# A change to a kernel

A Trainium2 kernel in raw Bass. Each change is traced through the code before it is run; then its result is given, and at the end why.

## The inputs

From the reference program:

~~~python
kernel_name = 'mk_gnn_preln_d2_gnn_r8_71c7cb'
~~~

The reference program's inputs, by name, type and shape:

~~~text
x: float32 [1024, 512]
src: int32 [16384]
dst: int32 [16384]
L0_gnn_Wq: float32 [512, 512]
L0_gnn_bq: float32 [512]
L0_gnn_Wk: float32 [512, 512]
L0_gnn_bk: float32 [512]
L0_gnn_Wv: float32 [512, 512]
L0_gnn_bv: float32 [512]
L1_gnn_W1: float32 [512, 512]
L1_gnn_b1: float32 [512]
L1_gnn_gamma: float32 [512]
L1_gnn_beta: float32 [512]
L1_gnn_W2: float32 [512, 512]
L1_gnn_b2: float32 [512]
~~~

## The kernel

This version passes the check below. Parts that the changes do not touch are left out, as marked.

~~~python
from contextlib import ExitStack
import concourse.bass as bass
from concourse import mybir
P = 128
N = 1024
D = 512
E = 16384
NT = N // P
KC = D // P
NCH = E // P
HALF = 512
WIN = 64
NW = N // WIN
UNROLL = 4
RING = 4
ORDER = (14, 15) + tuple(range(14))
ITEM_BANKS = 4
LOADS = 2
XT = 4
ADJ = 4
EXACT = 4096.0
SCALE = float(D) ** -0.5
NEG = -1.0e6
EPS = 1e-5
ALU = mybir.AluOpType
ACT = mybir.ActivationFunctionType
AX = mybir.AxisListType
F32 = mybir.dt.float32
F32R = mybir.dt.float32r
BF16 = mybir.dt.bfloat16
F16 = mybir.dt.float16
I32 = mybir.dt.int32
I16 = mybir.dt.int16
def gnn_kernel(nc, x, src, dst, Wq, bq, Wk, bk, Wv, bv, W1, b1, gamma, beta, W2, b2, out):
    ctx = ExitStack()
    def sb(name, shape, dt, where=ctx):
        return where.enter_context(nc.sbuf_tensor(name, shape, dt))
    def shared(*groups):
        made = []
        for g in groups:
            s = ExitStack()
            made += [sb(name, shape, dt, s) for name, shape, dt in g]
            s.close()
        return made
    def hold(name, kib):
        sb(name, [P, 256 * kib], F32)
    hT, pT, w2, _, w2_raw, g32 = shared(
# ... lines 48 to 52 left out
    wA, wA_raw, x1 = shared([("wA", [P, 2, KC, D], F32R)],
                            [("wA_raw", [P, 2, KC, D], F32)],
                            [("x1", [P, NT, D], F32)])
# ... lines 56 to 63 left out
    hold("region_qh", 32)
    kT, cnt = shared([("kT", [P, 2, KC, N], F32R)], [("cnt", [P, NT, N], F32R)])
    hold("region_kT", 32)
    v, zT = shared([("v", [P, NT, 2, D], F32R)], [("zT", [P, 2, KC, N], F32R)])
    hold("region_v", 32)
    T = sb("T", [P, 2, N], F32)
    cnt16 = sb("cnt16", [P, NT, NT, P], I16)
    adj = sb("adj", [P, ADJ, N], I16)
    xt = sb("xt", [P, XT, D], F32)
    ht, iota = shared([("ht", [P, D], F32)], [("iota", [P, HALF], F16)])
    hold("region_ht", 2)
    vb, iota_w, dcol, drel = shared([("vb", [P, 2, D], F32)],
                                    [("iota_w", [P, 2 * WIN, UNROLL], F16), ("dcol", [P, NCH + UNROLL], F16),
                                     ("drel", [P, 3, NCH + UNROLL], F16)])
    hold("region_vb", 4)
    dst_oh = sb("dst_oh", [P, RING, P, UNROLL], BF16)
    ecol = sb("ecol", [P, NCH + UNROLL], F32)
    hnT, res, res_h = shared(
        [("hnT", [P, 2, KC * P], F32R)],
        [("res", [P, HALF], F32R), ("res_h", [P, 2, P], F32R)])
    hold("region_hnT", 4)
    bias_row = sb("bias_row", [P, 2, D], F32)
    ident = sb("ident", [P, P], F32)
    identb = sb("identb", [P, P], BF16)
    zerob = sb("zerob", [P, P], BF16)
    half_pow = sb("half_pow", [P, NT], F32)
    bcol = sb("bcol", [P, 4, KC], F32)
    win0 = sb("win0", [P, 2], F32)
# ... lines 92 to 102 left out
    smx = sb("smx", [P, 4, NT], F32)
    bnst = sb("bnst", [P, 2, 6], F32)
    bnag = sb("bnag", [P, NT, 2], F32)
    lnb = sb("lnb", [P, 3, NT], F32)
    bnc = sb("bnc", [P, 4, KC], F32)
    ps = ctx.enter_context(nc.psum_tensor("ps", [P, 8, HALF], F32))
    bank = lambda b: ps[:, b, :]
    sem_names = """
    ident_zeroed ident_ready zeros_ready pad_ready iota_ready tables_ready consts
    dst_in src_in ext_ready ext_ps edge_f_ready ecol_ps ecol_ready drel_ready lim_ready lim_ps bounds_ready
    x_in0 x_in1 x_in2 x_in3 bk_in bcol_in bias_in b1_in
    wA_in0 wA_in1 wB_in0 wB_in1 w2_in0 w2_in1 w00_hi w_hi w_lo wp_lo
    bn1_ready ln_coef h_ready item_ps item_hi item_lo hT_half_used
    onehots onehots_used c_done c16 loops_added adj_in0 adj_in1 adj_in2 adj_in3
    deg_ready degm_ready degm_ps flag_ready dinv_ready
    s_ps mask_set masked top_ready exp_done rinv_ready pT_ps p_hi p_lo pv_ps xb_ready x1_ready
    bn_ready ln2_coef h2_ready h2T_ps h2T_hi h2T_lo w1_ps h1_tmp h1_hi h1_lo
    cnt_act cnt_dve bc_ps bc_ready agg1_ps g_ready g_stats z_coef z_ready z_hi z_lo
    w2_ps h2b_tmp h2b_hi h2b_lo agg2_ps out_ready out_done0 out_done1 out_done2 out_done3
    res_ready res_used pool_step dve_step
    """.split()
    S = {n: ctx.enter_context(nc.semaphore(n)) for n in sem_names}
    first_items = [("h", t, 0) for t in range(KC)]
    first_keys = [("k", 0, c) for c in range(KC)]
    ahead = [first_keys, [],
             [("v", 0, 0), ("h", 4, 0)], [("v", 1, 0), ("h", 5, 0)], [("v", 2, 0), ("h", 6, 0)], [("v", 3, 0), ("h", 7, 0)],
             [("v", 4, 0)], [("k", 1, 0), ("k", 1, 1)], [("k", 1, 2), ("k", 1, 3)], [("v", 5, 0)], [("v", 6, 0)],
             [("v", 7, 0)], [("q", 0, 0)], [("q", 0, 1)], [("q", 0, 2)], [("q", 0, 3)]]
    items = first_items + sum(ahead, []) + [("q", 1, c) for c in range(KC)]
    nth = lambda item: items.index(item) + 1
    item_bank = lambda item: 2 + item[2] if item in first_keys else 4 + items.index(item) % ITEM_BANKS
    def item_dest(item, part):
        what, n, c = item
        if what == "h":
            return hT[:, part, :, n * P:(n + 1) * P]
        if what == "k":
            return kT[:, part, c, n * HALF:(n + 1) * HALF]
        if what == "q":
            return qh[:, 4 * n:4 * n + 4, part, c * P:(c + 1) * P]
        return v[:, n, part, :]
    def item_ps(item):
        ps_ = bank(item_bank(item))
        if item[0] == "h":
            return ps_.rearrange("p (k n) -> p k n", k=KC)
        return ps_.rearrange("p (t n) -> p t n", t=4) if item[0] == "q" else ps_
# ... lines 148 to 150 left out
    def weight_load(i, j, what):
        k = KC // LOADS
        w, raw = weights[i][1:3]
        at, part = {"hi": (w, 0), "lo": (w, 1), "raw": (raw, 1)}[what]
        return at[:, part, j * k:(j + 1) * k, :]
    ACT_COUNTS, DVE_COUNTS = (0, 1, 2, 3), (4, 5, 6, 7)
    block = ctx.enter_context(nc.Block())
    @block.sync
    def _(sp):
        sp.dma_start(edge_i[:, 0, :], dst.rearrange("(c j) -> c j", j=P)).then_inc(S["dst_in"], 16)
        sp.dma_start(edge_i[:, 1, :], src.rearrange("(c j) -> c j", j=P)).then_inc(S["src_in"], 16)
        def load_x(n):
            if XT <= n < NT + XT:
                sp.wait_ge(S["h_ready"], n - XT + 1)
            if n >= NT + XT:
                sp.wait_ge(S["x1_ready"], n - NT - XT + 1)
            sp.dma_start(xt[:, n % XT, :], x[(n % NT) * P:(n % NT + 1) * P, :]).then_inc(S[f"x_in{n % XT}"], 16)
        def turn_counts(t):
            if t == 0:
                sp.wait_ge(S["c16"], 2 * NW)
            if t >= ADJ:
                sp.wait_ge(S["masked"], t - ADJ + 1)
            sp.dma_start_transpose(adj[:, t % ADJ, :].rearrange("p (b n) -> p b n", b=NT),
                                   cnt16[:, t, :, :].rearrange("p b n -> p (b n)")).then_inc(
                S[f"adj_in{t % ADJ}"], 16)
        def load_w(i):
            k = KC // LOADS
            for j in range(LOADS):
                sp.dma_start(weight_load(i, j, "raw"), weights[i][0].rearrange("(k p) n -> p k n", p=P)[
                    :, j * k:(j + 1) * k, :]).then_inc(S[f"{weights[i][3]}{j}"], 16)
# ... lines 181 to 183 left out
        sp.dma_start(bcol[:, 1, :], bk.rearrange("(c p) -> p c", p=P),
                     allow_slow_non_contiguous=True).then_inc(S["bk_in"], 16)
        load_w(1)
        for i, b in ((0, bq), (2, gamma), (3, beta)):
            sp.dma_start(bcol[:, i, :], b.rearrange("(c p) -> p c", p=P),
                         allow_slow_non_contiguous=True).then_inc(S["bcol_in"], 16)
        for t in range(XT, NT):
            load_x(t)
        sp.dma_start(bias_row[:, 0, :], bv.rearrange("(o n) -> o n", o=1).to_broadcast([P, D])).then_inc(S["bias_in"], 16)
        sp.dma_start(bias_row[:, 1, :], b1.rearrange("(o n) -> o n", o=1).to_broadcast([P, D])).then_inc(S["b1_in"], 16)
        for t in range(XT):
            load_x(NT + t)
        sp.wait_ge(S["item_ps"], nth(("k", 1, KC - 1)))
        load_w(2)
        sp.wait_ge(S["item_ps"], nth(("v", NT - 1, 0)))
        load_w(3)
        for t in range(ADJ):
            turn_counts(t)
        sp.wait_ge(S["item_ps"], len(items))
        load_w(4)
        for t in range(XT, NT):
            load_x(NT + t)
            if t >= 4:
                turn_counts(t)
        sp.wait_ge(S["xb_ready"], NT)
        sp.dma_start(bias_row[:, 0, :], b2.rearrange("(o n) -> o n", o=1).to_broadcast([P, D])).then_inc(S["bias_in"], 16)
        for t in range(NT):
            sp.wait_ge(S["out_ready"], t + 1)
            sp.dma_start(out[t * P:(t + 1) * P, :], xt[:, t % XT, :]).then_inc(S[f"out_done{t % XT}"], 16)
        for u in range(XT):
            sp.wait_ge(S[f"out_done{u}"], 16 * NT // XT)
    @block.gpsimd
    def _(pool):
        def pw(out_, in_, w):
            return pool.tensor_tensor(out_, in_, half_pow[:, 0:w], ALU.pow)
        pool.memset(ident[:, :], 0.0).then_inc(S["ident_zeroed"], 1)
        pool.iota(iota_w[:, :, :].rearrange("p (a d) u -> p a d u", a=2), pattern=[[N, 2], [1, WIN], [0, UNROLL]], base=0,
                  channel_multiplier=0, allow_small_or_imprecise_dtypes=True)
        pool.iota(win0[:, 0:1], pattern=[[0, 1]], base=0, channel_multiplier=WIN,
# ... lines 223 to 236 left out
        pool.wait_ge(S["ident_ready"], 1)
        pool.tensor_copy(identb[:, :], ident[:, :]).then_inc(S["consts"], 1)
        n_steps = [0]
        def step(ins):
            n_steps[0] += 1
            ins.then_inc(S["pool_step"], 1)
            pool.wait_ge(S["pool_step"], n_steps[0])
        def ln1(t):
            p = slice(t, t + 2)
            pool.wait_ge(S["bn1_ready"], t + 2)
            pool.tensor_scalar(lnc[:, 0, p], bnag1[:, p, 0], -1.0, 0.0, ALU.mult, ALU.add)
            step(pool.tensor_scalar(lnc[:, 1, p], bnag1[:, p, 1], 1.0, EPS, ALU.mult, ALU.add))
            step(pw(lnc[:, 2, p], lnc[:, 1, p], 2))
            pool.tensor_tensor(lnc[:, 3, p], lnc[:, 0, p], lnc[:, 2, p], ALU.mult).then_inc(S["ln_coef"], 2)
        def split_w(i, loads=range(LOADS)):
            for j in loads:
                pool.wait_ge(S["w_hi"], w_hi_count(i, j))
                pool.tensor_tensor(weight_load(i, j, "lo"), weight_load(i, j, "raw"), weight_load(i, j, "hi").bitcast(F32),
                                   ALU.subtract).then_inc(S["wp_lo"], 1)
        for t in range(0, NT, 2):
            ln1(t)
        pool.wait_ge(S["deg_ready"], 1)
        pw(dinv[:, :], deg[:, :], NT).then_inc(S["dinv_ready"], 1)
        def add_bv(t):
            n = NT + t
            if t == 0:
                pool.wait_ge(S["bias_in"], 16)
            pool.wait_ge(S[f"x_in{n % XT}"], 16 * (n // XT + 1))
            pool.tensor_tensor(xt[:, n % XT, :], xt[:, n % XT, :], bias_row[:, 0, :], ALU.add).then_inc(S["xb_ready"], 1)
        def mask_fill(t):
            if t >= 2:
                pool.wait_ge(S["pT_ps"], t - 1)
            pool.memset(T[:, t % 2, :], NEG / SCALE).then_inc(S["mask_set"], 1)
        def ln2_coef(t):
            pool.wait_ge(S["bn_ready"], t + 1)
            step(pool.tensor_scalar(lnb[:, 0, t:t + 1], bnag[:, t, 1:2], 1.0, EPS, ALU.mult, ALU.add))
            step(pw(lnb[:, 1, t:t + 1], lnb[:, 0, t:t + 1], 1))
            pool.tensor_scalar(lnb[:, 2, t:t + 1], bnag[:, t, 0:1], lnb[:, 1, t:t + 1], -1.0, ALU.mult,
                               ALU.mult).then_inc(S["ln2_coef"], 1)
        mask_fill(0)
        mask_fill(1)
        for t in range(XT):
            add_bv(t)
        split_w(3)
        for t in range(NT):
            ln2_coef(t)
# ... lines 283 to 288 left out
        for c in range(KC):
# ... lines 290 to 296 left out
            pool.tensor_tensor(bnc[:, 3, c:c + 1], bcol[:, 3, c:c + 1], bnc[:, 0, c:c + 1],
                               ALU.subtract).then_inc(S["z_coef"], 1)
    @block.scalar
    def _(act):
        def split_w(i, loads=range(LOADS)):
            for j in loads:
                act.wait_ge(S[f"{weights[i][3]}{j}"], weights[i][4])
                act.activation(weight_load(i, j, "hi"), weight_load(i, j, "raw"),
                               ACT.Copy).then_inc(S["w_hi"], 1)
        def layer_norm(t):
            act.wait_ge(S["ln_coef"], t + 1)
            if t >= KC:
                act.wait_ge(S["item_ps"], nth(("h", t - KC, 0)))
            act.activation(T[:, (t % KC) // 2, (t % 2) * D:(t % 2 + 1) * D], xt[:, t % XT, :], ACT.Relu,
                           bias=lnc[:, 3, t:t + 1], scale=lnc[:, 2, t:t + 1]).then_inc(S["h_ready"], 1)
        def counts(i):
            w = ORDER[i]
            rows = slice(w % 2 * WIN, (w % 2 + 1) * WIN)
            act.wait_ge(S["c_done"], i + 1)
            for a in range(2):
                act.activation(cnt16[rows, a * KC:(a + 1) * KC, w // 2, :],
                               ps[a * WIN:(a + 1) * WIN, i % 2, :].rearrange("p (s n) -> p s n", n=P), ACT.Copy,
                               accum_out=degp[rows, a, w // 2:w // 2 + 1]).then_inc(S["c16"], 1)
        def hi_of(item):
            what, n, c = item
            act.wait_ge(S["item_ps"], nth(item))
            if what in "kq":
                if item == ("q", 1, 0):
                    act.wait_ge(S["c_done"], NW)
                act.activation(item_dest(item, 0), item_ps(item), ACT.Identity,
                               bias=bcol[:, "qk".index(what), c:c + 1]).then_inc(S["item_hi"], 1)
            else:
                act.activation(item_dest(item, 0), item_ps(item), ACT.Copy).then_inc(S["item_hi"], 1)
        for t in range(KC):
            layer_norm(t)
# ... lines 332 to 336 left out
        for i in range(NW):
# ... lines 338 to 342 left out
                counts(i)
            if i < 2:
                layer_norm(KC + 2 * i)
                layer_norm(KC + 2 * i + 1)
            if i == 10:
                split_w(2)
                act.wait_ge(S["bcol_in"], 48)
        hi_of(("q", 1, 0))
        def softmax_exp(t):
            act.wait_ge(S["top_ready"], t + 1)
            act.activation(T[:, t % 2, :], T[:, t % 2, :], ACT.Exp, bias=smx[:, 1, t:t + 1], scale=SCALE,
                           accum_out=smx[:, 2, t:t + 1]).then_inc(S["exp_done"], 1)
        def p_hi(t):
            act.wait_ge(S["pT_ps"], t + 1)
            if t >= 2:
                act.wait_ge(S["pv_ps"], t - 1)
            act.activation(pT[:, t % 2, 0, :, :], ps[:, 4:6, :].rearrange("p a (k n) -> p (a k) n", n=P),
                           ACT.Copy).then_inc(S["p_hi"], 1)
        def h2_relu(t):
            act.wait_ge(S["ln2_coef"], t + 1)
            if t >= 1:
                act.wait_ge(S["h2T_ps"], t)
            act.activation(ht[:, :], x1[:, t, :], ACT.Relu, bias=lnb[:, 2, t:t + 1],
                           scale=lnb[:, 1, t:t + 1]).then_inc(S["h2_ready"], 1)
        def h2T_hi(t):
            act.wait_ge(S["h2T_ps"], t + 1)
            if t >= 1:
                act.wait_ge(S["w1_ps"], t)
            act.activation(hnT[:, 0, :], bank(7), ACT.Copy).then_inc(S["h2T_hi"], 1)
        def h1_hi(t):
            act.wait_ge(S["h1_tmp"], t + 1)
            act.activation(qh[:, t, 0, :], vb[:, t % 2, :], ACT.Copy, scale=dinv[:, t:t + 1]).then_inc(S["h1_hi"], 1)
        def count_parts(blocks):
            for b in blocks:
                act.activation(cnt[:, b, :].rearrange("p (s n) -> p s n", n=P), cnt16[:, :, b, :], ACT.Copy).then_inc(S["cnt_act"], 1)
        act.wait_ge(S["dinv_ready"], 1)
        for i in range(NT + 2):
            if i >= 2:
                h2_relu(i - 2)
                h2T_hi(i - 2)
            if i == 1:
                hi_of(("q", 1, 2))
                act.wait_ge(S["hT_half_used"], 1)
            if 1 <= i <= NT:
                p_hi(i - 1)
            if i == 1:
                hi_of(("q", 1, 3))
            if i == 0:
                hi_of(("q", 1, 1))
            if i < NT:
                softmax_exp(i)
            if i == 0:
                split_w(3)
            if i == NT + 1:
                act.wait_ge(S["bc_ps"], 1)
                act.activation(T[:, 1, :], ps[:, 4:6, :].rearrange("p a n -> p (a n)"),
                               ACT.Copy).then_inc(S["bc_ready"], 1)
            if i >= 2:
                h1_hi(i - 2)
            if 0 <= i - 3 < LOADS:
                split_w(4, (i - 3,))
            if i == NT - 1:
                act.wait_ge(S["s_ps"], NT)
                act.wait_ge(S["loops_added"], NT)
                count_parts(ACT_COUNTS)
        for c in range(KC):
            act.wait_ge(S["z_coef"], c + 1)
            act.activation(g32[:, c, :], g32[:, c, :], ACT.Relu, bias=bnc[:, 3, c:c + 1],
                           scale=bnc[:, 2, c:c + 1]).then_inc(S["z_ready"], 1)
            act.wait_ge(S["z_ready"], c + 1)
            act.activation(zT[:, 0, c, :], g32[:, c, :], ACT.Copy).then_inc(S["z_hi"], 1)
        for t in range(NT):
            act.wait_ge(S["h2b_tmp"], t + 1)
            act.activation(qh[:, t, 0, :], vb[:, t % 2, :], ACT.Copy, scale=dinv[:, t:t + 1]).then_inc(S["h2b_hi"], 1)
    @block.vector
    def _(dve):
        n_steps = [0]
        def step(ins):
            n_steps[0] += 1
            ins.then_inc(S["dve_step"], 1)
            dve.wait_ge(S["dve_step"], n_steps[0])
# ... lines 424 to 433 left out
        def stats(t):
            for u in (t, t + 1):
                dve.wait_ge(S[f"x_in{u % XT}"], 16 * (u // XT + 1))
                ins = dve.bn_stats(bnst1[:, u, :], xt[:, u % XT, :])
            step(ins)
            for u in (t, t + 1):
                dve.bn_aggr(bnag1[:, u, :], bnst1[:, u:u + 1, :]).then_inc(S["bn1_ready"], 1)
# ... lines 441 to 460 left out
        dve.wait_ge(S["lim_ps"], 1)
        dve.tensor_scalar(lohi[0:1, :], bank(0)[0:1, 0:NW], float(NCH), None, ALU.add).then_inc(S["bounds_ready"], 1)
        dve.wait_ge(S["bounds_ready"], 1)
        dve.wait_ge(S["ecol_ready"], 2)
        def add_loops(b):
            dve.wait_ge(S[f"adj_in{b % ADJ}"], 16 * (b // ADJ + 1))
            dve.tensor_tensor(cnt16[:, b, b, :], cnt16[:, b, b, :], identb[:, :],
                              ALU.add).then_inc(S["loops_added"], 1)
        def split_w(i, j):
            if (i, j) == (0, 0):
                dve.wait_ge(S["w00_hi"], 1)
            else:
                dve.wait_ge(S["w_hi"], w_hi_count(i, j))
            dve.tensor_tensor(weight_load(i, j, "lo"), weight_load(i, j, "raw"),
                              weight_load(i, j, "hi").bitcast(F32), ALU.subtract).then_inc(S["w_lo"], 1)
        def lo_of(item):
            what, n, c = item
            dve.wait_ge(S["item_hi"], nth(item))
            hi = item_dest(item, 0).bitcast(F32)
            if what in "kq":
                dve.scalar_tensor_tensor(out=item_dest(item, 1), in0=item_ps(item),
                                         scalar=bcol[:, "qk".index(what), c:c + 1], in1=hi, op0=ALU.add,
                                         op1=ALU.subtract).then_inc(S["item_lo"], 1)
            else:
                dve.tensor_tensor(item_dest(item, 1), item_ps(item), hi, ALU.subtract).then_inc(S["item_lo"], 1)
        made = dve.alloc_register("made")
        dve.reg_mov(made, 0)
# ... lines 488 to 490 left out
        def targets_of(i):
            if i >= 1:
                dve.wait_ge(S["drel_ready"], i)
            dve.tensor_scalar(drel[:, i % 3, :], dcol[:, :], float(-WIN * ORDER[i]), None,
                              ALU.add).then_inc(S["drel_ready"], 1)
        def bounds_of(i):
            return dve.value_load(lohi[0:1, ORDER[i]:ORDER[i] + 1], min_val=256, max_val=257 * NCH)
        def onehots(i, bounds):
            first, end = bounds & 255, bounds >> 8
            dve.wait_ge(S["drel_ready"], i + 1)
            with dve.Fori(first, end, UNROLL) as c:
# ... lines 502 to 507 left out
                dve.tensor_tensor(dst_oh[:, bass.ds(slot, 1), :, :].rearrange("p a n u -> p (a n) u"), iota_w[:, :, :],
                                  drel[:, i % 3, bass.ds(c, UNROLL)].rearrange("p (o u) -> p o u", o=1).to_broadcast(
                                      [P, P, UNROLL]), ALU.is_equal).then_inc(S["onehots"], 1)
                dve.reg_add(made, made, 1)
        targets_of(0)
# ... lines 513 to 544 left out
        lo_of(("q", 1, 0))
        def large_flag():
            dve.wait_ge(S["degm_ps"], 1)
            step(dve.tensor_reduce(degm[0:1, 1:2], bank(6)[0:1, 0:P], AX.X, ALU.max))
            step(dve.tensor_scalar(degm[0:1, 2:3], degm[0:1, 1:2], EXACT, None, ALU.is_gt))
            dve.tensor_copy(flag[0:1, 0:1], degm[0:1, 2:3]).then_inc(S["flag_ready"], 1)
        def mask_and_max(t):
            dve.wait_ge(S["mask_set"], t + 1)
            dve.wait_ge(S[f"adj_in{t % ADJ}"], 16 * (t // ADJ + 1))
            dve.wait_ge(S["s_ps"], t + 1)
            dve.copy_predicated(T[:, t % 2, :], adj[:, t % ADJ, :],
                                ps[:, 2 * (t % 2):2 * (t % 2) + 2, :].rearrange("p a n -> p (a n)")
                                ).then_inc(S["masked"], 1)
            dve.wait_ge(S["masked"], t + 1)
            step(dve.tensor_reduce(smx[:, 0, t:t + 1], T[:, t % 2, :], AX.X, ALU.max))
            dve.tensor_scalar(smx[:, 1, t:t + 1], smx[:, 0, t:t + 1], -SCALE, None, ALU.mult).then_inc(S["top_ready"], 1)
        def p_lo(t):
            dve.wait_ge(S["p_hi"], t + 1)
            dve.tensor_tensor(pT[:, t % 2, 1, :, :], ps[:, 4:6, :].rearrange("p a (k n) -> p (a k) n", n=P),
                              pT[:, t % 2, 0, :, :].bitcast(F32), ALU.subtract).then_inc(S["p_lo"], 1)
            dve.wait_ge(S["exp_done"], t + 1)
            dve.reciprocal(smx[:, 3, t:t + 1], smx[:, 2, t:t + 1]).then_inc(S["rinv_ready"], 1)
        def residual(t):
            n = NT + t
            dve.wait_ge(S["xb_ready"], t + 1)
            dve.wait_ge(S["rinv_ready"], t + 1)
            dve.wait_ge(S["pv_ps"], t + 1)
            dve.scalar_tensor_tensor(out=x1[:, t, :], in0=bank(6), scalar=smx[:, 3, t:t + 1], in1=xt[:, n % XT, :],
                                     op0=ALU.mult, op1=ALU.add).then_inc(S["x1_ready"], 1)
            dve.wait_ge(S["x1_ready"], t + 1)
            step(dve.bn_stats(bnst[:, 0, :], x1[:, t, :]))
            dve.bn_aggr(bnag[:, t, :], bnst[:, 0:1, :]).then_inc(S["bn_ready"], 1)
            dve.wait_ge(S["bn_ready"], t + 1)
        def h2T_lo(t):
            dve.wait_ge(S["h2T_hi"], t + 1)
            dve.tensor_tensor(hnT[:, 1, :], bank(7), hnT[:, 0, :].bitcast(F32), ALU.subtract).then_inc(S["h2T_lo"], 1)
        def h1_out(t):
            dve.wait_ge(S["w1_ps"], t + 1)
            dve.tensor_tensor(vb[:, t % 2, :], bank(7), bias_row[:, 1, :], ALU.add).then_inc(S["h1_tmp"], 1)
            dve.wait_ge(S["h1_hi"], t + 1)
            dve.scalar_tensor_tensor(out=qh[:, t, 1, :], in0=vb[:, t % 2, :], scalar=dinv[:, t:t + 1],
                                     in1=qh[:, t, 0, :].bitcast(F32), op0=ALU.mult,
                                     op1=ALU.subtract).then_inc(S["h1_lo"], 1)
        dve.wait_ge(S["b1_in"], 16)
        for i in range(NT + 2):
            if i >= 2:
                h2T_lo(i - 2)
            if i == 1:
                lo_of(("q", 1, 2))
            if 1 <= i <= NT:
                p_lo(i - 1)
            if i == 1:
                lo_of(("q", 1, 3))
            if i == 0:
                lo_of(("q", 1, 1))
                large_flag()
            if i < NT:
                mask_and_max(i)
                add_loops(i)
            if i >= 2:
                h1_out(i - 2)
            if i == NT - 1:
                dve.wait_ge(S["loops_added"], NT)
                for b in DVE_COUNTS:
                    dve.tensor_copy(cnt[:, b, :].rearrange("p (s n) -> p s n", n=P), cnt16[:, :, b, :]).then_inc(S["cnt_dve"], 1)
            if 1 <= i <= NT:
                residual(i - 1)
        def z_lo(c):
            dve.wait_ge(S["z_hi"], c + 1)
            dve.tensor_tensor(zT[:, 1, c, :], g32[:, c, :], zT[:, 0, c, :].bitcast(F32),
                              ALU.subtract).then_inc(S["z_lo"], 1)
        dve.wait_ge(S["flag_ready"], 1)
        large = dve.value_load(flag[0:1, 0:1], min_val=0, max_val=1)
        def rest_of_counts(g, cols, h_cols=None):
            with dve.If(large > 0):
                with dve.Fori(0, NT) as d:
# ... lines 621 to 625 left out
                    dve.tensor_tensor(res[:, 0:w].rearrange("p (s n) -> p s n", n=P),
                                      cnt16[:, cols.start // P:cols.stop // P, bass.ds(d, 1), :].rearrange(
                                          "p s t n -> p (s t) n"),
                                      cnt[:, bass.ds(d, 1), cols].rearrange("p t (s n) -> p (t s) n", n=P).bitcast(F32),
                                      ALU.subtract).then_inc(S["res_ready"], 1)
        dve.wait_ge(S["cnt_act"], len(ACT_COUNTS))
        dve.wait_ge(S["bc_ready"], 1)
        for c in range(KC):
            for n in range(2):
# ... lines 635 to 637 left out
                dve.tensor_tensor(g32[:, c, n * HALF:(n + 1) * HALF], bank(g),
                                  T[:, 1, n * HALF:(n + 1) * HALF], ALU.mult).then_inc(S["g_ready"], 1)
                dve.wait_ge(S["g_ready"], g + 1)
                step(dve.bn_stats(bnst[:, n, :], g32[:, c, n * HALF:(n + 1) * HALF]))
# ... lines 642 to 647 left out
        for t in range(NT + 1):
# ... lines 649 to 653 left out
            if t >= 1:
                u = t - 1
                dve.wait_ge(S["h2b_hi"], u + 1)
                dve.scalar_tensor_tensor(out=qh[:, u, 1, :], in0=vb[:, u % 2, :], scalar=dinv[:, u:u + 1],
                                         in1=qh[:, u, 0, :].bitcast(F32), op0=ALU.mult,
                                         op1=ALU.subtract).then_inc(S["h2b_lo"], 1)
        for t in range(NT):
            rest_of_counts(2 * KC + t, slice(t * P, (t + 1) * P))
            dve.wait_ge(S["agg2_ps"], t + 1)
            if t >= XT:
                dve.wait_ge(S[f"out_done{t % XT}"], 16 * (t // XT))
            dve.scalar_tensor_tensor(out=xt[:, t % XT, :], in0=bank(t), scalar=dinv[:, t:t + 1],
                                     in1=x1[:, t, :], op0=ALU.mult, op1=ALU.add).then_inc(S["out_ready"], 1)
    @block.tensor
    def _(pe):
        def three(out_, stat, mov, first, last):
            pe.matmul(out_, stat(1), mov(0), start=first, stop=False)
            pe.matmul(out_, stat(0), mov(1), start=False, stop=False)
            return pe.matmul(out_, stat(0), mov(0), start=False, stop=last)
# ... lines 673 to 686 left out
        def make(item):
            what, n, c = item
            i = nth(item)
            if i > ITEM_BANKS:
                pe.wait_ge(S["item_lo"], max(n for n, other in enumerate(items[:i - 1], 1)
                                             if item_bank(other) == item_bank(item)))
            if what == "h":
                pe.wait_ge(S["h_ready"], n + 1)
                for k in range(KC):
                    m = pe.transpose(bank(item_bank(item))[:, k * P:(k + 1) * P],
                                     T[:, (n % KC) // 2, (n % 2) * D + k * P:(n % 2) * D + (k + 1) * P], ident[:, :])
                m.then_inc(S["item_ps"], 1)
                return
            pe.wait_ge(S["item_lo"], nth(("h", n if what == "v" else 4 * n + 3, 0)))
            if (n, c) == (0, 0):
                pe.wait_ge(S["w_lo"], LOADS * ("kvq".index(what) + 1))
            if item == ("q", 1, 2):
                pe.wait_ge(S["flag_ready"], 1)
            for k in range(KC):
                if what == "v":
                    m = three(bank(item_bank(item)), lambda a: hT[:, a, k, n * P:(n + 1) * P],
                              lambda a: wB[:, a, k, :], k == 0, k == KC - 1)
                else:
                    m = three(bank(item_bank(item)), lambda a: wA[:, a, k, c * P:(c + 1) * P],
                              lambda a: hT[:, a, k, n * HALF:(n + 1) * HALF], k == 0, k == KC - 1)
                if (item, k) == (("q", 1, KC - 1), KC // 2 - 1):
                    m.then_inc(S["hT_half_used"], 1)
            m.then_inc(S["item_ps"], 1)
        def bounds_of(i):
            return pe.value_load(lohi[0:1, ORDER[i]:ORDER[i] + 1], min_val=256, max_val=257 * NCH)
# ... lines 717 to 735 left out
        pe.wait_ge(S["lim_ready"], 1)
        pe.transpose(bank(0)[:, 0:P], lim[:, 4:5].to_broadcast([P, P]), ident[:, :]).then_inc(S["lim_ps"], 1)
        make(("h", 2, 0))
        make(("h", 3, 0))
        pe.wait_ge(S["bounds_ready"], 1)
        def keys_pass(c, part, other, ks, first=False, last=False):
            for k in ks:
                m = pe.matmul(bank(item_bank(first_keys[c])), wA[:, part, k, c * P:(c + 1) * P], hT[:, other, k, 0:HALF],
                              start=first and k == 0, stop=last and k == KC - 1)
            return m
        def finish_keys():
            pe.wait_ge(S["w_lo"], LOADS)
            for c in range(KC):
                keys_pass(c, 1, 0, range(KC), last=True).then_inc(S["item_ps"], 1)
        half = KC // LOADS
        pe.wait_ge(S["item_hi"], nth(("h", KC - 1, 0)))
        pe.wait_ge(S["w00_hi"], 1)
        pe.wait_ge(S["ecol_ready"], 2)
        for c in range(KC):
            if c >= 2:
                pe.wait_ge(S["item_lo"], nth(("h", c - 2, 0)))
            keys_pass(c, 0, 0, range(half), first=True)
        pe.wait_ge(S["w_hi"], w_hi_count(0, 1))
        for c in range(KC):
            keys_pass(c, 0, 0, range(half, KC))
        pe.wait_ge(S["item_lo"], nth(("h", KC - 1, 0)))
        for c in range(KC):
            keys_pass(c, 0, 1, range(KC))
# ... lines 764 to 775 left out
        def scores(t):
            if t == 0:
                pe.wait_ge(S["c16"], 2 * NW)
                pe.wait_ge(S["item_lo"], nth(("q", 0, KC - 1)))
            if t == 4:
                pe.wait_ge(S["item_lo"], len(items))
            if t >= 2:
                pe.wait_ge(S["masked"], t - 1)
            for n in range(2):
                for k in range(KC):
                    if (n, k) == (1, KC - 1) and t >= 2:
                        h2_turn(t - 2)
                    m = three(bank(2 * (t % 2) + n), lambda a: qh[:, t, a, k * P:(k + 1) * P],
                              lambda a: kT[:, a, k, n * HALF:(n + 1) * HALF], k == 0, k == KC - 1)
            m.then_inc(S["s_ps"], 1)
        def p_turn(t):
            pe.wait_ge(S["exp_done"], t + 1)
            if t == 0:
                pe.wait_ge(S["item_lo"], nth(("q", 1, 1)))
            if t >= 1:
                pe.wait_ge(S["p_lo"], t)
            for k in range(NT):
                m = pe.transpose(ps[:, 4 + k // 4, (k % 4) * P:(k % 4 + 1) * P], T[:, t % 2, k * P:(k + 1) * P],
                                 ident[:, :])
            m.then_inc(S["pT_ps"], 1)
        def weighted_v(t):
            pe.wait_ge(S["p_lo"], t + 1)
            if t == 0:
                pe.wait_ge(S["item_lo"], nth(("q", 1, 2)))
            if t >= 1:
                pe.wait_ge(S["x1_ready"], t)
            for k in range(NT):
                m = three(bank(6), lambda a: pT[:, t % 2, a, k, :], lambda a: v[:, k, a, :], k == 0, k == NT - 1)
            m.then_inc(S["pv_ps"], 1)
        def h2_turn(t):
            pe.wait_ge(S["h2_ready"], t + 1)
            if t == 0:
                pe.wait_ge(S["item_lo"], nth(("q", 1, 3)))
            if t >= 1:
                pe.wait_ge(S["h1_tmp"], t)
            for k in range(KC):
                m = pe.transpose(bank(7)[:, k * P:(k + 1) * P], ht[:, k * P:(k + 1) * P], ident[:, :])
            m.then_inc(S["h2T_ps"], 1)
        def times_w1(t):
            pe.wait_ge(S["h2T_lo"], t + 1)
            if t == 0:
                pe.wait_ge(S["wp_lo"], LOADS)
            for k in range(KC):
                m = three(bank(7), lambda a: hnT[:, a, k * P:(k + 1) * P], lambda a: wB[:, a, k, :],
                          k == 0, k == KC - 1)
            m.then_inc(S["w1_ps"], 1)
        def rest_of_counts(g, product):
            with pe.If(large > 0):
                with pe.Fori(0, NT) as d:
                    pe.wait_ge(S["res_ready"], d + g * NT + 1)
                    product(1, d)
                    product(0, d).then_inc(S["res_used"], 1)
        def agg1(groups, ds):
            for g in groups:
                c, n = divmod(g, 2)
                for d in ds:
                    if g == 0:
                        pe.wait_ge(S["h1_lo"], d + 1)
                        if d in ACT_COUNTS:
                            pe.wait_ge(S["cnt_act"], ACT_COUNTS.index(d) + 1)
                        else:
                            pe.wait_ge(S["cnt_dve"], DVE_COUNTS.index(d) + 1)
                    for a in (1, 0):
                        last = d == NT - 1 and a == 0
                        if last:
                            rest_of_counts(g, lambda a, d: pe.matmul(bank(g), res_h[:, a, :], res[:, :], start=False,
                                                                     stop=False, skip_group_check=True))
                        m = pe.matmul(bank(g), qh[:, d, a, c * P:(c + 1) * P],
                                      cnt[:, d, n * HALF:(n + 1) * HALF], start=(d == 0 and a == 1), stop=last)
                if NT - 1 in ds:
                    m.then_inc(S["agg1_ps"], 1)
        for i in range(NT):
            scores(i)
            if i == 0:
                pe.wait_ge(S["degm_ready"], 1)
                pe.wait_ge(S["item_lo"], nth(("q", 0, 2)))
                pe.transpose(bank(6)[:, 0:P], degm[:, 0:1].to_broadcast([P, P]), ident[:, :]).then_inc(S["degm_ps"], 1)
                make(("q", 1, 1))
            if i >= 1:
                p_turn(i - 1)
            if i == 1:
                make(("q", 1, 2))
                make(("q", 1, 3))
            if i >= 2:
                times_w1(i - 2)
            if i >= 1:
                weighted_v(i - 1)
        pe.wait_ge(S["flag_ready"], 1)
        large = pe.value_load(flag[0:1, 0:1], min_val=0, max_val=1)
        pe.sem_inc(S["res_used"], 1)
        early = (0, 4, 1, 5, 2, 3)
        pe.wait_ge(S["masked"], NT - 1)
        agg1((0, 1), early)
        h2_turn(NT - 2)
        p_turn(NT - 1)
        times_w1(NT - 2)
        weighted_v(NT - 1)
        pe.wait_ge(S["masked"], NT)
        agg1((2, 3), early)
        h2_turn(NT - 1)
        pe.wait_ge(S["dinv_ready"], 1)
        pe.wait_ge(S["p_lo"], NT)
        for b in range(NT):
            m = pe.transpose(ps[:, 4 + b // 4, (b % 4) * P:(b % 4 + 1) * P], dinv[:, b:b + 1].to_broadcast([P, P]), ident[:, :])
        m.then_inc(S["bc_ps"], 1)
        agg1((0, 1, 2, 3), range(NT - 2, NT - 1))
        times_w1(NT - 1)
        pe.wait_ge(S["bc_ready"], 1)
        agg1((4, 5), range(0, NT - 1))
        agg1((0, 1, 2, 3, 4, 5), range(NT - 1, NT))
        pe.wait_ge(S["h1_tmp"], NT)
        agg1((6, 7), range(0, NT))
        def times_w2(t, ks):
            if 0 in ks:
                pe.wait_ge(S["g_ready"], t + 1)
            for k in ks:
                m = three(bank(t), lambda a: zT[:, a, k, t * P:(t + 1) * P], lambda a: w2[:, a, k, :],
                          k == 0, k == KC - 1)
            if KC - 1 in ks:
                m.then_inc(S["w2_ps"], 1)
# ... lines 901 to 932 left out
_INS = ["x", "src", "dst", "L0_gnn_Wq", "L0_gnn_bq", "L0_gnn_Wk", "L0_gnn_bk", "L0_gnn_Wv", "L0_gnn_bv",
        "L1_gnn_W1", "L1_gnn_b1", "L1_gnn_gamma", "L1_gnn_beta", "L1_gnn_W2", "L1_gnn_b2"]
def kernel(**inputs):
# ... lines 936 to 940 left out
    for name in _INS:
        a = np.ascontiguousarray(inputs[name])
        arrays[name + "_in"] = a
        args.append(nc.dram_tensor(name + "_in", a.shape, mybir.dt.from_np(a.dtype), kind="ExternalInput").ap())
    args.append(nc.dram_tensor("out_0", (N, D), F32, kind="ExternalOutput").ap())
# ... lines 946 to 949 left out
~~~

## The check

Each version is built for the chip and then run in the instruction-level simulator with its race detector on. The run must end, and the outputs must be finite and agree with the reference within bounds. A version can fail by a data race, a semaphore race, a deadlock, NaN or inf, wrong values, a read of memory that it has not written, or a refusal by the build. The simulator fills memory that was never written with NaN and refuses most reads of bytes that still belong to an earlier tile. The race detector takes semaphore waits and drains, with what follows from them, as order. Queue order serves between TensorE's matmuls and transposes, except in the row-tile case below; on another engine it does not order a compute instruction's write after an earlier compute instruction's read, whatever the distance. It also counts as data races, when nothing orders them, two engines on one PSUM bank and 32-partition quadrant, reads included; two matmuls from different row tiles of one tiling mode into one bank and quadrant; and two Pool instructions in which different Q7 cores both read or both write the same 16 partitions, the cores being counted from each operand's start partition. A wait on an engine's compute instruction covers its earlier compute instructions. Most reads of SBUF or PSUM bytes last written under another tensor's name are refused, padding included.

## Change 1, to the kernel above

~~~diff
--- before.py
+++ after.py
@@ -17,7 +17,8 @@
 ITEM_BANKS = 4
 LOADS = 2
 XT = 4
-ADJ = 4
+ADJ = 2
+P_UNIT = 32768.0
 EXACT = 4096.0
 SCALE = float(D) ** -0.5
 NEG = -1.0e6
@@ -76,7 +77,9 @@
                                     [("iota_w", [P, 2 * WIN, UNROLL], F16), ("dcol", [P, NCH + UNROLL], F16),
                                      ("drel", [P, 3, NCH + UNROLL], F16)])
     hold("region_vb", 4)
-    dst_oh = sb("dst_oh", [P, RING, P, UNROLL], BF16)
+    p16T = sb("p16T", [P, 2, NT, P], F16)
+    dst_oh, p16 = shared([("dst_oh", [P, RING, P, UNROLL], BF16)], [("p16", [P, 2, N], F16)])
+    hold("region_dst_oh", 4)
     ecol = sb("ecol", [P, NCH + UNROLL], F32)
     hnT, res, res_h = shared(
         [("hnT", [P, 2, KC * P], F32R)],
@@ -115,7 +118,7 @@
     bn1_ready ln_coef h_ready item_ps item_hi item_lo hT_half_used
     onehots onehots_used c_done c16 loops_added adj_in0 adj_in1 adj_in2 adj_in3
     deg_ready degm_ready degm_ps flag_ready dinv_ready
-    s_ps mask_set masked top_ready exp_done rinv_ready pT_ps p_hi p_lo pv_ps xb_ready x1_ready
+    s_ps mask_set masked top_ready exp_done rinv_ready p16_hi p16_lo p16_hi_in p16_lo_in p_hi p_lo pv_ps xb_ready x1_ready
     bn_ready ln2_coef h2_ready h2T_ps h2T_hi h2T_lo w1_ps h1_tmp h1_hi h1_lo
     cnt_act cnt_dve bc_ps bc_ready agg1_ps g_ready g_stats z_coef z_ready z_hi z_lo
     w2_ps h2b_tmp h2b_hi h2b_lo agg2_ps out_ready out_done0 out_done1 out_done2 out_done3
@@ -197,14 +200,23 @@
         load_w(2)
         sp.wait_ge(S["item_ps"], nth(("v", NT - 1, 0)))
         load_w(3)
+        def turn_p(t, part, split, done, landed):
+            sp.wait_ge(S[split], t + 1)
+            if t >= 1:
+                sp.wait_ge(S[done], t)
+            sp.dma_start_transpose(p16T[:, part, :, :], p16[:, part, :]).then_inc(S[landed], 16)
         for t in range(ADJ):
             turn_counts(t)
-        sp.wait_ge(S["item_ps"], len(items))
-        load_w(4)
-        for t in range(XT, NT):
-            load_x(NT + t)
-            if t >= 4:
-                turn_counts(t)
+        for t in range(NT):
+            turn_p(t, 0, "p16_hi", "p_hi", "p16_hi_in")
+            turn_p(t, 1, "p16_lo", "p_lo", "p16_lo_in")
+            if t == 0:
+                sp.wait_ge(S["item_ps"], len(items))
+                load_w(4)
+            if t + ADJ < NT:
+                turn_counts(t + ADJ)
+            if XT <= t + 3 < NT:
+                load_x(NT + t + 3)
         sp.wait_ge(S["xb_ready"], NT)
         sp.dma_start(bias_row[:, 0, :], b2.rearrange("(o n) -> o n", o=1).to_broadcast([P, D])).then_inc(S["bias_in"], 16)
         for t in range(NT):
@@ -265,7 +277,7 @@
             pool.tensor_tensor(xt[:, n % XT, :], xt[:, n % XT, :], bias_row[:, 0, :], ALU.add).then_inc(S["xb_ready"], 1)
         def mask_fill(t):
             if t >= 2:
-                pool.wait_ge(S["pT_ps"], t - 1)
+                pool.wait_ge(S["p16_lo"], t - 1)
             pool.memset(T[:, t % 2, :], NEG / SCALE).then_inc(S["mask_set"], 1)
         def ln2_coef(t):
             pool.wait_ge(S["bn_ready"], t + 1)
@@ -352,12 +364,16 @@
             act.wait_ge(S["top_ready"], t + 1)
             act.activation(T[:, t % 2, :], T[:, t % 2, :], ACT.Exp, bias=smx[:, 1, t:t + 1], scale=SCALE,
                            accum_out=smx[:, 2, t:t + 1]).then_inc(S["exp_done"], 1)
+        def p16_hi(t):
+            act.wait_ge(S["exp_done"], t + 1)
+            if t >= 1:
+                act.wait_ge(S["p16_hi_in"], 16 * t)
+            act.activation(p16[:, 0, :], T[:, t % 2, :], ACT.Copy, scale=P_UNIT).then_inc(S["p16_hi"], 1)
         def p_hi(t):
-            act.wait_ge(S["pT_ps"], t + 1)
+            act.wait_ge(S["p16_hi_in"], 16 * (t + 1))
             if t >= 2:
                 act.wait_ge(S["pv_ps"], t - 1)
-            act.activation(pT[:, t % 2, 0, :, :], ps[:, 4:6, :].rearrange("p a (k n) -> p (a k) n", n=P),
-                           ACT.Copy).then_inc(S["p_hi"], 1)
+            act.activation(pT[:, t % 2, 0, :, :], p16T[:, 0, :, :], ACT.Copy, scale=1.0 / P_UNIT).then_inc(S["p_hi"], 1)
         def h2_relu(t):
             act.wait_ge(S["ln2_coef"], t + 1)
             if t >= 1:
@@ -377,22 +393,24 @@
                 act.activation(cnt[:, b, :].rearrange("p (s n) -> p s n", n=P), cnt16[:, :, b, :], ACT.Copy).then_inc(S["cnt_act"], 1)
         act.wait_ge(S["dinv_ready"], 1)
         for i in range(NT + 2):
+            if 2 <= i <= NT:
+                p_hi(i - 1)
             if i >= 2:
                 h2_relu(i - 2)
                 h2T_hi(i - 2)
+            if i < NT:
+                softmax_exp(i)
+            if i == 1:
+                act.wait_ge(S["hT_half_used"], 1)
+                p_hi(0)
+            if i < NT:
+                p16_hi(i)
+            if i == 0:
+                hi_of(("q", 1, 1))
+                split_w(3)
             if i == 1:
                 hi_of(("q", 1, 2))
-                act.wait_ge(S["hT_half_used"], 1)
-            if 1 <= i <= NT:
-                p_hi(i - 1)
-            if i == 1:
                 hi_of(("q", 1, 3))
-            if i == 0:
-                hi_of(("q", 1, 1))
-            if i < NT:
-                softmax_exp(i)
-            if i == 0:
-                split_w(3)
             if i == NT + 1:
                 act.wait_ge(S["bc_ps"], 1)
                 act.activation(T[:, 1, :], ps[:, 4:6, :].rearrange("p a n -> p (a n)"),
@@ -558,18 +576,25 @@
             dve.wait_ge(S["masked"], t + 1)
             step(dve.tensor_reduce(smx[:, 0, t:t + 1], T[:, t % 2, :], AX.X, ALU.max))
             dve.tensor_scalar(smx[:, 1, t:t + 1], smx[:, 0, t:t + 1], -SCALE, None, ALU.mult).then_inc(S["top_ready"], 1)
-        def p_lo(t):
-            dve.wait_ge(S["p_hi"], t + 1)
-            dve.tensor_tensor(pT[:, t % 2, 1, :, :], ps[:, 4:6, :].rearrange("p a (k n) -> p (a k) n", n=P),
-                              pT[:, t % 2, 0, :, :].bitcast(F32), ALU.subtract).then_inc(S["p_lo"], 1)
+        def p16_lo(t):
+            dve.wait_ge(S["p16_hi"], t + 1)
+            if t >= 1:
+                dve.wait_ge(S["p16_lo_in"], 16 * t)
+            dve.scalar_tensor_tensor(out=p16[:, 1, :], in0=T[:, t % 2, :], scalar=P_UNIT, in1=p16[:, 0, :], op0=ALU.mult,
+                                     op1=ALU.subtract).then_inc(S["p16_lo"], 1)
             dve.wait_ge(S["exp_done"], t + 1)
             dve.reciprocal(smx[:, 3, t:t + 1], smx[:, 2, t:t + 1]).then_inc(S["rinv_ready"], 1)
+        def p_lo(t):
+            dve.wait_ge(S["p16_lo_in"], 16 * (t + 1))
+            if t >= 2:
+                dve.wait_ge(S["pv_ps"], t - 1)
+            dve.tensor_scalar(pT[:, t % 2, 1, :, :], p16T[:, 1, :, :], 1.0 / P_UNIT, None, ALU.mult).then_inc(S["p_lo"], 1)
         def residual(t):
             n = NT + t
             dve.wait_ge(S["xb_ready"], t + 1)
             dve.wait_ge(S["rinv_ready"], t + 1)
             dve.wait_ge(S["pv_ps"], t + 1)
-            dve.scalar_tensor_tensor(out=x1[:, t, :], in0=bank(6), scalar=smx[:, 3, t:t + 1], in1=xt[:, n % XT, :],
+            dve.scalar_tensor_tensor(out=x1[:, t, :], in0=bank(4), scalar=smx[:, 3, t:t + 1], in1=xt[:, n % XT, :],
                                      op0=ALU.mult, op1=ALU.add).then_inc(S["x1_ready"], 1)
             dve.wait_ge(S["x1_ready"], t + 1)
             step(dve.bn_stats(bnst[:, 0, :], x1[:, t, :]))
@@ -578,31 +603,39 @@
         def h2T_lo(t):
             dve.wait_ge(S["h2T_hi"], t + 1)
             dve.tensor_tensor(hnT[:, 1, :], bank(7), hnT[:, 0, :].bitcast(F32), ALU.subtract).then_inc(S["h2T_lo"], 1)
-        def h1_out(t):
+        def h1_tmp(t):
             dve.wait_ge(S["w1_ps"], t + 1)
             dve.tensor_tensor(vb[:, t % 2, :], bank(7), bias_row[:, 1, :], ALU.add).then_inc(S["h1_tmp"], 1)
+        def h1_lo(t):
             dve.wait_ge(S["h1_hi"], t + 1)
             dve.scalar_tensor_tensor(out=qh[:, t, 1, :], in0=vb[:, t % 2, :], scalar=dinv[:, t:t + 1],
                                      in1=qh[:, t, 0, :].bitcast(F32), op0=ALU.mult,
                                      op1=ALU.subtract).then_inc(S["h1_lo"], 1)
         dve.wait_ge(S["b1_in"], 16)
         for i in range(NT + 2):
+            if 2 <= i <= NT:
+                p_lo(i - 1)
             if i >= 2:
                 h2T_lo(i - 2)
-            if i == 1:
-                lo_of(("q", 1, 2))
-            if 1 <= i <= NT:
-                p_lo(i - 1)
-            if i == 1:
-                lo_of(("q", 1, 3))
-            if i == 0:
-                lo_of(("q", 1, 1))
-                large_flag()
             if i < NT:
                 mask_and_max(i)
                 add_loops(i)
+            if i == 0:
+                large_flag()
+            if i == 1:
+                p_lo(0)
             if i >= 2:
-                h1_out(i - 2)
+                h1_tmp(i - 2)
+            if i < NT:
+                p16_lo(i)
+            if i == 0:
+                lo_of(("q", 1, 1))
+            if i == 1:
+                dve.wait_ge(S["hT_half_used"], 1)
+                lo_of(("q", 1, 2))
+                lo_of(("q", 1, 3))
+            if i >= 2:
+                h1_lo(i - 2)
             if i == NT - 1:
                 dve.wait_ge(S["loops_added"], NT)
                 for b in DVE_COUNTS:
@@ -788,24 +821,13 @@
                     m = three(bank(2 * (t % 2) + n), lambda a: qh[:, t, a, k * P:(k + 1) * P],
                               lambda a: kT[:, a, k, n * HALF:(n + 1) * HALF], k == 0, k == KC - 1)
             m.then_inc(S["s_ps"], 1)
-        def p_turn(t):
-            pe.wait_ge(S["exp_done"], t + 1)
-            if t == 0:
-                pe.wait_ge(S["item_lo"], nth(("q", 1, 1)))
-            if t >= 1:
-                pe.wait_ge(S["p_lo"], t)
-            for k in range(NT):
-                m = pe.transpose(ps[:, 4 + k // 4, (k % 4) * P:(k % 4 + 1) * P], T[:, t % 2, k * P:(k + 1) * P],
-                                 ident[:, :])
-            m.then_inc(S["pT_ps"], 1)
         def weighted_v(t):
+            pe.wait_ge(S["p_hi"], t + 1)
             pe.wait_ge(S["p_lo"], t + 1)
-            if t == 0:
-                pe.wait_ge(S["item_lo"], nth(("q", 1, 2)))
             if t >= 1:
                 pe.wait_ge(S["x1_ready"], t)
             for k in range(NT):
-                m = three(bank(6), lambda a: pT[:, t % 2, a, k, :], lambda a: v[:, k, a, :], k == 0, k == NT - 1)
+                m = three(bank(4), lambda a: pT[:, t % 2, a, k, :], lambda a: v[:, k, a, :], k == 0, k == NT - 1)
             m.then_inc(S["pv_ps"], 1)
         def h2_turn(t):
             pe.wait_ge(S["h2_ready"], t + 1)
@@ -856,8 +878,6 @@
                 pe.wait_ge(S["item_lo"], nth(("q", 0, 2)))
                 pe.transpose(bank(6)[:, 0:P], degm[:, 0:1].to_broadcast([P, P]), ident[:, :]).then_inc(S["degm_ps"], 1)
                 make(("q", 1, 1))
-            if i >= 1:
-                p_turn(i - 1)
             if i == 1:
                 make(("q", 1, 2))
                 make(("q", 1, 3))
@@ -872,7 +892,6 @@
         pe.wait_ge(S["masked"], NT - 1)
         agg1((0, 1), early)
         h2_turn(NT - 2)
-        p_turn(NT - 1)
         times_w1(NT - 2)
         weighted_v(NT - 1)
         pe.wait_ge(S["masked"], NT)
~~~

### Trace

1. Hunks in order.
- `ADJ` 4→2, new `P_UNIT`.
- New `p16T` [P,2,NT,P] F16; `p16` [P,2,N] F16 shares bytes with `dst_oh`, held by `region_dst_oh`.
- Semaphores: `pT_ps` goes; `p16_hi p16_lo p16_hi_in p16_lo_in` come.
- SP: `turn_p` transposes `p16`→`p16T`; `load_w(4)`, `turn_counts`, `load_x` are reordered.
- Pool: `mask_fill` waits on `p16_lo`.
- ACT: new `p16_hi`; `p_hi` reads `p16T`; loop reordered.
- DVE: new `p16_lo`; `p_lo` reads `p16T`; `residual` reads bank 4; `h1_out` split; loop reordered.
- PE: `p_turn` removed; `weighted_v` writes bank 4 and drops its `("q",1,2)` wait.

2. Space. `adj` shrinks by 2·1024·2 = 4 KiB, `p16T` adds 2·8·128·2 = 4 KiB. `dst_oh` is 4·128·4·2 = 4096 B, `p16` is 2·1024·2 = 4096 B, and the hold is 4 KiB. Net growth is zero. Names are 102 or fewer, with three added, against the 256 semaphores on the core, of which some are reserved.

3. Operands. The transpose source `p16[:, part, :]` is [128,1024] of 2-byte type, the destination [128,8,128] in SBUF, issued from SP, as the Trainium skill ("DMA: Bandwidth & Descriptors") requires. All transposes stay on the SP stream. Preceding sizes are multiples of 32 B where printed. Values: exp ≤ 1 times 32768 stays below the F16 maximum 65504. The residue `T*P_UNIT - hi` is at most 16, so it is finite and precise.

4. Item banks. `items` has 4 h items, then 4 first keys (indices 4–7), v0,h4,v1,h5,v2,h6,v3,h7 (8–15), v4 (16), k10–k13 (17–20), v5–v7 (21–23), q00–q03 (24–27), q10–q13 (28–31). Outside the first keys, bank = 4 + index % 4: q10→4, q11→5, q12→6, q13→7. `len(items)` = 32. This agrees with the old waits: `("q",1,2)` guarded bank 6, `("q",1,3)` guards bank 7.

5. Bank 4 for `weighted_v(0)`. The last readers are `hi_of` and `lo_of(("q",1,0))`, count 29. No direct wait remains. PE waits `p_lo ≥ 1`, incremented by DVE `p_lo(0)`, which comes after `lo_of(("q",1,0))` on DVE; a wait on an engine's compute instruction covers its earlier compute instructions. `p_hi ≥ 1` covers ACT likewise. For t ≥ 1 `x1_ready ≥ t` covers `residual(t-1)`. Closed.

6. Banks 4–5 for the `dinv` transposes after `h2_turn(7)`. Bank 4 is now read by `residual(7)`. `h2_turn(7)` waits `h2_ready ≥ 8` ← `h2_relu(7)` waits `ln2_coef ≥ 8` ← Pool waits `bn_ready ≥ 8` ← `bn_aggr` after `residual(7)`. The chain orders it.

7. `p16` over `dst_oh`. The readers of `dst_oh` sit in the left-out PE counts loop. `p16_hi(0)` follows `counts(15)` on ACT, which waits `c_done ≥ 16`; `p16_lo(0)` waits `p16_hi ≥ 1`. Both halves are fully written under the name `p16` before `turn_p(0)` reads them. Rewrites wait `p16_hi_in ≥ 16t` and `p16_lo_in ≥ 16t`. `p16T` rewrites wait `p_hi ≥ t` and `p_lo ≥ t`. Each landed semaphore has one DMA in flight, because `turn_p(t)` waits on a split that waited for 16t.

8. The move of the `hT_half_used` wait. `hT` and `pT` share bytes. `hT_half_used` is incremented by PE in `make(("q",1,3))` after k = 1, the last reads of `hT[:, a, 0:2, :]` from item q13. Before the change `p_hi(0)` waited on it and `p_lo(0)` waited `p_hi ≥ 1`, so the DVE write was covered through ACT. Now `p_lo(0)` waits only `p16_lo_in ≥ 16`, and in the DVE loop at i == 1 the order is `mask_and_max(1)`, `add_loops(1)`, `p_lo(0)`, `p16_lo(1)`, and only then `dve.wait_ge(S["hT_half_used"], 1)`. Does any other chain cover it?
- `p16_lo_in ≥ 16` ← `turn_p(0,1)` ← `p16_lo ≥ 1`, `p16_hi ≥ 1` ← `exp_done ≥ 1` ← `scores(0)`. The SP wait on `item_ps ≥ 32` comes after both `turn_p(0, ·)`.
- `mask_and_max(1)` waits `s_ps ≥ 2`, that is `scores(1)`; PE issues `make(q12)` and `make(q13)` after `scores(1)`.
- `adj_in1 ≥ 16` ← `turn_counts(1)`, issued before the loop. `mask_set ≥ 2` has no wait.
- `lo_of(q11)` at i == 0 covers `item_ps ≥ 30` only.

Nothing orders `p_lo(0)` against the q12 and q13 matmuls.

9. Do the bytes overlap? The shapes of `hT` and `pT` are in left-out lines 48–52, so only the indexing speaks. `hT[:, part, k, n]` has KC·N·4 = 16 KiB per part. `pT[:, t%2, a, k, :]` has NT·128·4 = 4 KiB per (slot, part). At a common base with those orders, `pT[:,0,1]` is bytes 4096–8191, which is `hT[:,0,1,:]`, columns 0–1023. Slot 0 is bytes 0–8191, exactly k = 0,1 of part 0, which matches the increment at k = 1. Items q12 and q13 read `hT[:, a, k, 512:1024]`; for a = 0, k = 1 that is bytes 6144–8191. The DVE write of `p_lo(0)` lands on them. If it runs first, PE reads bytes written under the name `pT`; if it runs later, the write is unordered after the read.

10. Which happens first? After `s_ps = 2`, PE starts q12 at once (`flag_ready` and `item_lo` 27 are long met). DVE first runs `copy_predicated`, a reduce over 1024 columns and `add_loops`, about 3 µs. q12 takes 12 matmuls of 512 columns, roughly 3 µs or more; its k = 1 reads come early. So PE reads k = 1 first and `p_lo(0)` then writes with no order: a race. q13 would read overwritten bytes afterwards.

11. Deadlock. ACT i=0: `softmax_exp(0)`, `p16_hi(0)`, `hi_of(q11)`; DVE i=0: mask, flag, `p16_lo(0)`, `lo_of(q11)`; all met. At i=1 ACT waits `hT_half_used`, which needs q13, which needs only `item_lo` counts up to 28; then `p_hi(0)`, `p16_hi(1)`, `hi_of(q12)`, `hi_of(q13)`. `weighted_v(0)` needs `p_hi`, `p_lo`: met. SP at t=0 waits `item_ps ≥ 32`: met, then `masked ≥ 1`. At t=1 `load_x(12)` waits `x1_ready ≥ 1` from `residual(0)` at DVE i=1, reachable. ACT i=2 `p_hi(1)` needs `turn_p(1,0)`: met. DVE i=2 `p_lo(1)`, `h2T_lo(0)` ← `h2_turn(0)` in `scores(2)`, needing `item_lo ≥ 32` from i=1. At t=4 `load_x(15)` waits `x1_ready ≥ 4` from DVE i=4. No cycle shows; Pool lines 283–288 are left out.

12. `mask_fill(t)` waits `p16_lo ≥ t-1`; `p16_lo(t-2)` is the last reader of that `T` slot and itself waited on `p16_hi`. `turn_counts(t+2)` waits `masked ≥ t+1`. Both close.

13. Forecast. The one fault found is the `p_lo(0)` write into `pT[:,0,1]`, unordered against PE's reads of `hT` in q12 and q13 on every schedule. The read of `pT`-named bytes by q13 would come after the racing write. The version should fail with a data race; a refused read is the second candidate, and the overlap rests on left-out shapes.

Verdict before the run: it fails with a data race (chance of passing: 7 in 100).

### Result

The version failed with a data race.

~~~text
RaceCondition: Single-core race (core 0)
WRITE(pT) without proper synchronization with prior op READ(hT) which is PE instruction #572, but this WRITE is only synchronized with PE instructions through #554.
Prior Instruction I-5020 :  PE Matmult out=[dt.float32@ps_set+3584:[[4096, 128], [1, 512]]] in=[dt.float32r@hT_set+1536:[[8192, 128], [1, 512]], dt.float32r@wA_set+896:[[4096, 128], [1, 128]]] start_tensor_calc=False stop_tensor_calc=False tile_size=(128, 128) tile_position=(0, 0)  update:S[hT_half_used]++1
Current Instruction I-2350 : DVE TensorScalarPtr wait:S[p16_lo_in]>=16 out=[dt.float32r@pT_set+1024:[[4096, 128], [1, 1024]]] in=[dt.float16@p16T_set+1024:[[2048, 128], [1, 1024]], 0.000030517578125] op0=AluOpType.mult reverse0=False op1=AluOpType.bypass reverse1=False apply_transpose=False is_tensor_scalar_addr=False is_scalar_tensor_tensor=False is_tensor_tensor_scan=False negate_second_output=False  update:S[p_lo]++1
~~~

## Trying a fix

Step 8 found it; step 9 gives the bytes. `pT_set+1024` is `p_lo(0)`. `hT_set+1536` is the `("q", 1, 3)` matmul at k = 1, instruction #572, 18 past #554, the last of `scores(1)`. The wait on `hT_half_used` must precede `p_lo(0)` on DVE.

~~~diff
--- before.py
+++ after.py
@@ -624,4 +624,5 @@
                 large_flag()
             if i == 1:
+                dve.wait_ge(S["hT_half_used"], 1)
                 p_lo(0)
             if i >= 2:
@@ -632,5 +633,4 @@
                 lo_of(("q", 1, 1))
             if i == 1:
-                dve.wait_ge(S["hT_half_used"], 1)
                 lo_of(("q", 1, 2))
                 lo_of(("q", 1, 3))
~~~

The wait covers every PE read through item q13's k = 1, hence all `hT` bytes under slot 0. Slot 1 is first written after `lo_of(("q", 1, 3))`. PE reaches that increment after `scores(1)` with `flag_ready` and `item_lo` at most 28, all supplied in DVE's round 0, so no cycle arises. Space and counts stay unchanged. The remaining risk is a second fault, such as `p16` over `dst_oh` or something in left-out lines. Chance of passing: 85 in 100.

The patched version passed the check.

The passing run confirms that the moved wait cures the race in the simulator; the patched version was not run on a chip. It holds `p_lo(0)` and the later `p16_lo(1)` behind `hT_half_used`. Three corrections: "must precede" is too strong, as a `p_hi` wait would serve; ACT's `p_hi(1)` follows `hi_of(("q", 1, 3))`; `item_lo` through 29 comes before "DVE's round 0", which supplies `flag_ready`.

## Why change 1 failed

The rule comes from the check: queue order on DVE says nothing about PE, so a write after another engine's read needs a semaphore chain. Before the change `p_lo` waited on `p_hi`, which ACT incremented after `act.wait_ge(S["hT_half_used"], 1)`. The change took that link away.

A chip is exposed as well: the Trainium skill ("Trainium Architecture — The Big Picture") says engines synchronize only through semaphores, so an early write would corrupt operands of these query matmuls (not run).

The trace in hindsight. Step 8 decided it. Step 9 inferred the overlap from indexing, the shapes being left out; the message confirms it.

False steps:
- Step 2, "102 or fewer": the list has 104 names before the change and 107 after.
- Step 10, "q13 would read overwritten bytes afterwards", and step 13, "would come after the racing write": in the run the k = 1 read of `("q", 1, 3)` was the prior access. Step 10 rested on guessed timings.

Step 7 rested on the left-out PE counts loop. The patched version leaves what steps 3, 5, 6 and 7 rest on unchanged, which settles them for the simulator. Step 11's order changed by one wait, and the run ended without a deadlock.

To carry over. When a change replaces the semaphore that an instruction waits on, list what the old wait covered through other engines. For the first write into aliased bytes, check on each engine that writes that a wait ahead of that write covers the earlier reads of those bytes, directly or through a chain over another engine.
